# A change to a kernel

A Trainium2 kernel in raw Bass. Each change is traced through the code before it is run; then its result is given, and at the end why.

## The inputs

The reference program's inputs, by name, type and shape:

~~~text
L0_attn_a_h: float32 [8, 512, 128]
L0_attn_a_Wqvk: float32 [128, 384]
L0_attn_a_Wo: float32 [128, 128]
L0_attn_b_Wq: float32 [128, 128]
L0_attn_b_bq: float32 [128]
L0_attn_b_Wdown: float32 [128, 32]
L0_attn_b_bdown: float32 [32]
L0_attn_b_Wup: float32 [32, 256]
L0_attn_b_bup: float32 [256]
L0_attn_b_Wout: float32 [128, 128]
L0_attn_b_bout: float32 [128]
L0_ffn_gate_w: float32 [128, 24]
L0_ffn_gate_b: float32 [24]
L0_ffn_w1: float32 [24, 128, 512]
L0_ffn_b1: float32 [24, 512]
L0_ffn_w2: float32 [24, 512, 128]
L0_ffn_b2: float32 [24, 128]
~~~

## The kernel

This version passes the check below. Parts that the changes do not touch are left out, as marked.

~~~python
import math
from contextlib import ExitStack
import concourse.bass as bass
from concourse import mybir
F32 = mybir.dt.float32
BF16 = mybir.dt.bfloat16
I32 = mybir.dt.int32
ALU = mybir.AluOpType
ACT = mybir.ActivationFunctionType
AX = mybir.AxisListType
P = 128
D = 128
BATCH, SEQ = 8, 512
TILES = BATCH * SEQ // P
TPB = SEQ // P
H, HD = 16, 8
QUADS = H // 4
UNITS = BATCH * QUADS
STEPS = 10
# ... lines 20 to 22 left out
PT_SLOTS = 2 * STEPS
QS_RING, KT_RING, V_RING = 4, 4, 12
# ... lines 25 to 29 left out
HALF = 64
K48 = SLOTS * HD
LATENT = 32
NE, FF = 24, 512
FC = FF // P
GT = 4
TOKENS = TILES * P
REGION = TOKENS + P
DUMMY = NE * REGION
ROW_W = D + 2
STEP = 8
READ_AT = 4
WEIGHTS_AHEAD = 3
SPIN_TURNED, SPIN_QUERIES, SPIN_EXPS = 2, 2, 18
ROW_TILES = STEP * -(-((2 * TOKENS - NE) // P + NE) // STEP)
GROUPS = TILES // GT
CELLS = GROUPS * NE
HEAD = CELLS - NE - 1
EARLY_GROUPS = GROUPS - 2
# ... lines 49 to 54 stand in the diff
COMBINE_AT = [last_tile_of(0) + 6]
for g in range(1, GROUPS - 1):
    COMBINE_AT.append(max(last_tile_of(g) + 6, COMBINE_AT[-1] + (8 if g < 3 else 4)))
SEND_AT = [min(at + 12, ROW_TILES - 1) if g < GROUPS - 2 else ROW_TILES for g, at in enumerate(COMBINE_AT)]
W2_EXPERTS = 6
NOWHERE = 2 * 2 * TOKENS
def hybrid_layer(nc, h, Wqvk, Wo, gate_w, gate_b, w1, w2pack, b1, b2, Wq, bq, Wdown, bdown, Wup, bup, Wout, bout, out):
    ctx = ExitStack()
    with ctx:
# ... lines 64 to 69 left out
        X = sb("X", [P, TILES, D])
        NHALF = sb("NHALF", [P, GT])
        ONE = sb("ONE", [P, 1])
        IDF = sb("IDF", [P, P])
        IDB = sb("IDB", [P, P], BF16)
# ... lines 75 to 79 left out
        WO = sb("WO", [D, D])
# ... lines 81 to 90 left out
        V = sb("V", [P, V_RING, H, HD + 1])
# ... lines 92 to 95 left out
        OS = sb("OS", [P, 2, SEQ])
        RS = sb("RS", [P, 4 * TPB])
        WV = sb("WV", [P, TPB, D])
        WVT = sb("WVT", [D, TPB, P])
        XG = sb("XG", [P, 2, GT, 2, ROW_W])
        XGT = sb("XGT", [D, GT, P])
# ... lines 102 to 106 left out
        GW = sb("GW", [D, NE])
# ... lines 108 to 110 left out
        ONESB = sb("ONESB", [P, P], BF16)
# ... lines 112 to 121 left out
        IOTA_J = sb("IOTA_J", [ROW_TILES, 1])
# ... lines 123 to 125 left out
        MSK = sb("MSK", [P, GT, NE], BF16)
# ... lines 127 to 134 left out
        def scratch(sizes):
            at, pieces = 0, []
# ... lines 137 to 145 left out
        ERF = sb("ERF", [ROW_TILES, 2])
# ... lines 147 to 152 left out
        XI = sb("XI", [P, STEP, ROW_W])
        XI_I, XG_I = (x.bitcast(I32) for x in (XI[:, :, :], XG[:, :, :, :, :]))
        XIT = sb("XIT", [D, 2, P])
        weights = PT[:, :, :].rearrange("p s t -> p (s t)")
        in_keys = weights[:, 0:STEP * FF]
        W1 = in_keys.rearrange("p (a n) -> p a n", a=STEP)
        HT = QT[:, :, :, :, :].rearrange("p a g s t -> p (a g s t)").bitcast(F32).rearrange("p (a c t) -> p a c t", a=2, c=FC)
# ... lines 160 to 207 left out
        e_tables = sem("e_tables")
        f_load = [sem(f"f_load{i}") for i in range(STEP)]
        f_xiT = sem("f_xiT")
        f_xit = sem("f_xit")
        f_up = sem("f_up")
# ... lines 213 to 215 left out
        f_ys = [sem(f"f_ys{i}") for i in range(STEP)]
# ... lines 217 to 267 left out
        banks = [ps(f"bank{i}", [P, SEQ]) for i in range(8)]
# ... lines 269 to 271 left out
        psG = banks[7]
# ... lines 273 to 279 left out
        psXI, psH, psY = banks[0:2], banks[2:4], (banks[4], banks[6])
# ... lines 281 to 303 left out
        max_done = sem("max_done")
# ... lines 305 to 308 left out
        exp_done = sem("exp_done")
        pv_done = sem("pv_done")
# ... lines 311 to 329 left out
        def routed(n):
            return not isinstance(n, int) or 0 <= n < TILES // GT
# ... lines 332 to 349 left out
        def ffn_consts_pool(pool):
# ... lines 351 to 355 left out
            pool.memset(XI[:, :, :], 0.0).then_inc(f_const, 1)
# ... lines 357 to 362 left out
            pool.iota(DEST[:, :, :], pattern=[[P, TILES], [TOKENS, 2]], base=0, channel_multiplier=1).then_inc(f_const, 1)
# ... lines 364 to 366 left out
            pool.iota(XI_I[:, :, D + 1], pattern=[[0, STEP]], base=NOWHERE, channel_multiplier=0).then_inc(f_const, 1)
            pool.memset(DE[:, NE - 1:CELLS - 1:NE], float(1 - NE)).then_inc(f_const, 1)
            pool.memset(DE[:, CELLS - 1:CELLS], 0.0).then_inc(f_const, 1)
        def empty_rows(sp, ph, c):
# ... lines 371 to 376 left out
            if c == GROUPS // 2 - 1:
                sp.dma_start(places[:, TOKENS:REGION, :].rearrange("e p w -> p e w")[:, 0:NE],
                             XI[:, 0:1, :].broadcast_to([P, NE, ROW_W])).then_inc(f_empty[c], 16)
                if ph == 0:
                    sp.dma_start(rows_in[DUMMY:DUMMY + P, :], XI[:, 0, :]).then_inc(f_empty[c], 16)
# ... lines 382 to 393 left out
        def tiles_at(x, T, count=1):
# ... lines 395 to 456 left out
        def route_normalize(act, n, par, T0, t):
            if t == 0:
                wait(act, r_scat[par], 16 * GT * (n - par))
                act.wait_ge(r_rstd, n + 1)
            a = act.activation(XG[:, par, t, 0, 0:D], row_at(X, T0 + t), ACT.Identity, scale=RSG[:, t:t + 1],
                               bias=SHG[:, t:t + 1])
            if t == GT - 1:
                a.then_inc(r_xg, 1)
        def route_numbers(pool, n, par, T0):
            wait(pool, r_scat[par], 16 * GT * (n - par))
            pool.tensor_copy(XG_I[:, par, :, :, D + 1], tiles_at(DEST, T0, GT)).then_inc(r_number, 1)
# ... lines 468 to 475 stand in the diff
        def route_copy(act, n):
            act.wait_ge(r_xT, n + 1)
            act.activation(XGT[:, :, :], psG[:, :].rearrange("p (t c) -> p t c", t=GT), ACT.Copy).then_inc(r_xTc, 1)
# ... lines 479 to 481 left out
        def route_logits(pe, n):
            pe.wait_ge(r_xTc, n + 1)
            for t in range(GT):
                mm = pe.matmul(psG[:, t * NE:(t + 1) * NE], XGT[:, t, :], GW[:, :], start=True, stop=True)
            mm.then_inc(r_lg, 1)
        def linker(dve, done, base):
            count = [0]
            def link(ins):
                count[0] += 1
                ins.then_inc(done, 1)
                dve.wait_ge(done, base + count[0])
# ... lines 493 to 497 left out
        def route_top(dve, n, i):
            k = 0 if i < 7 else 1
            wait(dve, r_link, R_LINKS * n + i)
            if i == 0:
                dve.wait_ge(r_lg, n + 1)
                a = dve.tensor_tensor(LG[:, :, :], psG[:, 0:GT * NE].rearrange("p (t e) -> p t e", e=NE), over_t(GB[:, :]), ALU.add)
            if i in (1, 7):
                a = dve.tensor_reduce(TOP[:, k, :], LG[:, :, :], AX.X, ALU.max)
            if i in (2, 8):
                a = dve.tensor_tensor(CAND[:, :, :], LG[:, :, :], over_e(TOP[:, k, :]), ALU.is_lt)
            if i in (3, 9):
                a = dve.scalar_tensor_tensor(CAND[:, :, :], CAND[:, :, :], float(NE), over_t(IOTA_E[:, :]), ALU.mult, ALU.add)
            if i in (4, 10):
                a = dve.tensor_reduce(IDX[:, :], CAND[:, :, :], AX.X, ALU.min)
            if i in (5, 11):
                a = dve.tensor_tensor(O1H[k][:, :, :], over_t(IOTA_E[:, :]), over_e(IDX[:, :]), ALU.is_equal)
            if i == 6:
                a = dve.scalar_tensor_tensor(LG[:, :, :], O1H[0][:, :, :], NEG, LG[:, :, :], ALU.mult, ALU.add)
            if i == 7:
                a = dve.tensor_reduce(TOP2, LG[:, :, :], AX.X, ALU.max)
            a.then_inc(r_link, 1)
            if i == 8:
                dve.tensor_tensor(TDIF[:, :], TOP2, TOP[:, 0, :], ALU.subtract).then_inc(r_top, 1)
            if i == 11:
                dve.wait_ge(r_link, R_LINKS * n + 12)
                dve.tensor_tensor(MSK[:, :, :], O1H[0][:, :, :], O1H[1][:, :, :], ALU.add).then_inc(r_mask, 1)
# ... lines 524 to 529 left out
        def route_ranks(pe, n):
            pe.wait_ge(r_mask, n + 1)
            ranks = psG[:, GT * NE:(2 * GT + 1) * NE].rearrange("p (t e) -> p t e", e=NE)
            pe.matmul(ranks[:, 0:GT], UT[:, :], MSK[:, :, :], start=True, stop=False, skip_group_check=True)
            for b in range(GT):
                mm = pe.matmul(ranks[:, b + 1:GT + 1], ONESB[:, :], MSK[:, b:b + 1, :].broadcast_to([P, GT - b, NE]),
                               start=False, stop=(b == GT - 1), skip_group_check=True)
            mm.then_inc(r_rank, 1)
        def route_rows(dve, n, par, i):
            wait(dve, r_link, R_LINKS * n + 12 + min(i, 3))
            before, after = (RUNS[:, n % GROUPS + more, :] for more in range(2))
            if i == 0:
                dve.wait_ge(r_rank, n + 1)
                ranks = psG[:, GT * NE:2 * GT * NE].rearrange("p (t e) -> p t e", e=NE)
                dve.tensor_tensor(CAND[:, :, :], ranks, over_t(before), ALU.add)
                dve.tensor_tensor(RANKS[:, :, :], ranks, over_t(before), ALU.add).then_inc(r_link, 1)
                dve.wait_ge(r_exp, n + 1)
                dve.tensor_scalar(EXP1[:, :], EXPD[:, :], 1.0, None, ALU.add).then_inc(r_g1, 1)
            if i == 1:
                dve.tensor_tensor(after, before, psG[:, 2 * GT * NE:(2 * GT + 1) * NE], ALU.add)
                dve.tensor_tensor(O1H[0][:, :, :], O1H[0][:, :, :], CAND, ALU.mult)
                c = dve.tensor_tensor(O1H[1], O1H[1], RANKS[:, :, :], ALU.mult)
                c.then_inc(r_link, 1)
                dve.wait_ge(r_g1, n + 1)
                dve.reciprocal(XG[:, par, :, 0, D], EXP1[:, :]).then_inc(r_g2, 1)
            if i == 2:
                for k in range(2):
                    c = dve.tensor_reduce(POSF[:, :, k], O1H[k][:, :, :], AX.X, ALU.add)
                c.then_inc(r_link, 1)
                dve.wait_ge(r_g2, n + 1)
                dve.tensor_tensor(XG[:, par, :, 1, D], EXPD[:, :], XG[:, par, :, 0, D], ALU.mult).then_inc(r_gate, 1)
            if i == 3:
                dve.tensor_copy(POS[:, par, :, :], POSF[:, :, :]).then_inc(r_pos, 1)
# ... lines 563 to 566 left out
        def keep_scaled(act, n, T0, tiles=range(GT)):
            act.wait_ge(r_more, n - GROUPS + 1)
            for t in tiles:
                a = act.activation(row_at(X, T0 + t), row_at(X, T0 + t), ACT.Identity, scale=RSG1[:, t:t + 1], bias=SHG[:, t:t + 1])
            if t == GT - 1:
                a.then_inc(r_xadd, 1)
        def route_keep(eng, n, par, T0):
            eng.tensor_tensor(tiles_at(X, T0, GT), tiles_at(X, T0, GT), XG[:, par, :, 0, 0:D], ALU.add).then_inc(r_xadd, 1)
# ... lines 575 to 586 left out
        def table_step(dve, ph, before):
            wait(dve, e_link, E_LINKS * ph + before)
            return slice(0, ROW_TILES), (lambda ins: ins.then_inc(e_link, 1))
# ... lines 590 to 623 left out
        def early_step(dve, ph, i):
            full, most, taken, begin = (x[ph] for x in (TFULL, TMOST, TTAKEN, TBEGIN))
            e = EARLY_CELLS
            if i == 0:
                if ph == 0:
                    dve.wait_ge(parts_done, 2 * UNITS)
                counts_to_tiles(dve, ph, 0, 0, 0, EARLY_GROUPS + 1)
            if 4 <= i < 7:
                counts_to_tiles(dve, ph, 3, i - 3, 0, EARLY_GROUPS + 1)
            if 10 <= i < 12:
                cell_places(dve, ph, 10, i - 10, most, 0, e)
            if 13 <= i < 16:
                passed_cells(dve, ph, 13, i - 13, 0, e, ERF[:, :])
            if i in (1, 2, 3, 7, 8, 9, 12, 16, 17, 18, 19, 20):
                rows, link = table_step(dve, ph, i - (i > 17))
            if i == 1:
                link(dve.tensor_scalar(TI[ph][:, e:e + NE], TK[ph][:, e:e + NE], 0.0, None, ALU.add))
            if i == 2:
                link(dve.tensor_scalar(TI[ph][:, e:e + NE], TI[ph][:, e:e + NE], 7, None, ALU.arith_shift_right))
            if i == 3:
                link(dve.tensor_copy(full, TI[ph][:, e:e + NE]))
            if i == 7:
                link(dve.tensor_tensor(most.rearrange("p (q e) -> p q e", e=NE),
                                       TK[ph][:, 0:e + NE].rearrange("p (q e) -> p q e", e=NE),
                                       full.unsqueeze(1).broadcast_to([ROW_TILES, EARLY_GROUPS + 1, NE]), ALU.min))
            if i == 8:
                link(dve.tensor_tensor(TN[ph][:, 0:e], most[:, NE:NE + e], most[:, 0:e], ALU.subtract))
            if i == 9:
                link(dve.tensor_tensor_scan(TEND[ph][:, 0:e], ones_over(e), TN[ph][:, 0:e], 0.0, ALU.mult, ALU.add))
            if i == 12:
                link(dve.memset(TV[ph][:, e:e + 1], float(DUMMY)))
            if i == 16:
                link(dve.tensor_tensor(ERF[:, 1:2], ERF[:, 1:2], TV[ph][:, 0:1], ALU.add))
            if i == 17:
                dve.scalar_tensor_tensor(ERF[:, 1:2], IOTA_J[:, :], float(P), ERF[:, 1:2], ALU.mult, ALU.add).then_inc(e_flat, 1)
            if i == 18:
                link(dve.tensor_tensor(begin, TEND[ph][:, 0:e], TN[ph][:, 0:e], ALU.subtract))
            if i == 19:
                link(dve.tensor_scalar(taken, TEND[ph][:, 0:e], float(EARLY), None, ALU.min))
            if i == 20:
                link(dve.scalar_tensor_tensor(taken, begin, float(EARLY), taken, ALU.min, ALU.subtract))
# ... lines 665 to 688 left out
        def tail_step(dve, ph, i):
# ... lines 690 to 701 left out
                link(dve.tensor_tensor_scan(TEND[ph][:, cells - 1:CELLS], ones_over(NE + 1), TN[ph][:, cells - 1:CELLS], 0.0,
                                            ALU.mult, ALU.add))
# ... lines 704 to 710 stand in the diff
            for i, out in enumerate(turned_tables(ph, late)):
                mm = pe.matmul(out, ERF[:, i:i + 1], IDF[0:ROW_TILES, 0:(ROW_TILES - EARLY if late else EARLY)],
                               start=True, stop=True)
            mm.then_inc(e_turned, 1)
        def whole_tables(dve, ph, late):
            experts, places = turned_tables(ph, late)
            at = slice(EARLY, ROW_TILES) if late else slice(0, EARLY)
            dve.wait_ge(e_turned, 2 * ph + late + 1)
            dve.tensor_scalar(EJ[:, at], experts, float(NE - 1), None, ALU.min)
# ... lines 720 to 768 stand in the diff
            def read(j0):
                eng.load(regs, table[0:1, j0:j0 + count])
                return [eng.snap(r, min_val=0, max_val=most) for r in regs]
            return read
        def read_ahead(eng, ph, name, *tables):
            readers = [[numbers(eng, f"{name}{h}_{i}_", table, most) for i, (table, most) in enumerate(tables)]
                       for h in range(2)]
            def read(c):
                if c == EARLY // STEP:
                    eng.wait_ge(e_tables, 2 * ph + 2)
                if c < ROW_TILES // STEP:
                    now[c % 2] = [r(STEP * c) for r in readers[c % 2]]
            return read
        def tile_number(j, i=0):
            return now[j // STEP % 2][i][j % STEP]
        def over_rows(body, read=None, back=READ_AT):
            if read:
                read(0)
            for j in range(ROW_TILES):
                if read and j % STEP == back:
                    read(j // STEP + 1)
                body(j, j % STEP)
        def per_buffer(ph, j, dmas):
            return 16 * dmas * (ph * (ROW_TILES // STEP) + j // STEP + 1)
        def sent_before(eng, ph, j, back):
            if j >= back or ph == 1:
                eng.wait_ge(f_ys[(j - back) % STEP], per_buffer(ph, j - back, 1))
# ... lines 796 to 798 left out
            eng.dma_start(arrived(g)[:, k, :, :],
                          rows_out_v[:, k, g * GT:(g + 1) * GT, :]).then_inc(f_yc[g], 16)
# ... lines 801 to 809 stand in the diff
                sp.dma_start(W1[:, u, :], w1[bass.ds(e, 1), :, :].rearrange("a p n -> (a p) n")).then_inc(f_load[u], 16)
            def load_rows(j, u):
# ... lines 812 to 822 stand in the diff
                if j in (0, EARLY):
                    for par in range(2):
# ... lines 825 to 830 stand in the diff
                load_weights(j, j % STEP)
            def send_tiles(T0, T1):
# ... lines 833 to 844 left out
            for j in range(ROW_TILES):
                if j % STEP == READ_AT and j // STEP + 1 != EARLY // STEP:
                    read(j // STEP + 1)
                if j == EARLY:
                    read(EARLY // STEP)
                body(j, j % STEP)
            for i in range(STEP):
                sp.wait_ge(f_ys[i], 16 * (ROW_TILES // STEP) * (ph + 1))
# ... lines 853 to 858 left out
            if ph == 1:
                for g in range(GROUPS - 1):
                    if SEND_AT[g] >= ROW_TILES:
                        send_tiles(g * GT, (g + 1) * GT)
                send_tiles(TILES - GT, TILES - 2)
                send_tiles(TILES - 2, TILES)
        def experts_pool(pool, ph):
            base = ph * ROW_TILES
            def body(j, u):
                last_group_pool(pool, ph, j)
                pool.wait_ge(f_y, base + j + 1)
                wait(pool, e_settled, base + j)
# ... lines 871 to 878 left out
            if ph == 0:
                for i in range(STEP):
                    pool.wait_ge(f_ys[i], 16 * (ROW_TILES // STEP))
                pool.memset(XI[:, :, :], 0.0).then_inc(f_refill, 1)
                pool.wait_ge(f_refill, 1)
                pool.iota(XI_I[:, :, D + 1], pattern=[[0, STEP]], base=NOWHERE, channel_multiplier=0).then_inc(f_refill, 1)
# ... lines 885 to 893 stand in the diff
                e = tile_number(j)
                act.wait_ge(f_up, base + j + 1)
                for c in range(FC):
                    a = act.activation(HT[:, u % 2, c, :], psH[u % 2][:, c * P:(c + 1) * P], ACT.Gelu,
                                       bias=B1[:, bass.ds(e * FC + c, 1)])
                a.then_inc(f_gelu, 1)
                last_group_act(act, ph, j)
            over_rows(gelu, read_ahead(act, ph, f"act_expert{ph}", (EJ, NE - 1)))
            if ph == 1:
# ... lines 903 to 919 stand in the diff
                    pe.wait_ge(f_y, base + j - 1)
                pe.wait_ge(f_gelu, base + j + 1)
                for c in range(FC):
                    mm = pe.matmul(psY[u % 2][:, 0:D], HT[:, u % 2, c, :],
                                   W2[:, bass.ds(e, 1), c * D:(c + 1) * D].rearrange("p a d -> p (a d)"),
                                   start=(c == 0), stop=(c == FC - 1))
                mm.then_inc(f_down, 1)
# ... lines 927 to 943 stand in the diff
            if half == 0:
                dve.wait_ge(f_yc[g], 32 * (ph + 1))
            dve.tensor_tensor(y[:, 0], y[:, 0], y[:, 1], ALU.add).then_inc(f_ysum, 1)
        def add_to_tokens(dve, ph, g, half):
            dve.wait_ge(f_ysum, 2 * (ph * GROUPS + g) + half + 1)
            x = tiles_at(X, GT * g + 2 * half, 2)
# ... lines 950 to 960 stand in the diff
                dve.tensor_tensor(YB[:, u % 2, :], psY[u % 2][:, 0:D], B2R[:, bass.ds(e * D, D)], ALU.add).then_inc(f_biased, 1)
                sent_before(dve, ph, j, 4)
                dve.wait_ge(f_biased, base + j + 1)
# ... lines 964 to 970 stand in the diff
                    step = j - COMBINE_AT[g]
# ... lines 972 to 975 left out
                    if ph == 0 and g < 2:
# ... lines 977 to 980 left out
                        if step == 7:
# ... lines 982 to 989 stand in the diff
                    if g == GROUPS - 1 or COMBINE_AT[g] + step >= ROW_TILES:
                        combine(dve, ph, g, step)
        def over_eights(slot):
            for T in range(-3, EARLY_SLICE):
# ... lines 994 to 999 left out
        def attb_pool(pool):
# ... lines 1001 to 1008 left out
            def slot(T, s, g):
# ... lines 1010 to 1013 left out
                if s % GT == 3 and routed(g - 1):
                    route_power(pool, GROUPS + g - 1)
                if s % GT == 0 and routed(g - 2):
                    route_numbers(pool, GROUPS + g - 2, g % 2, GT * (g - 2))
                if s % GT == 1 and routed(g - 3):
                    route_settle(pool, GROUPS + g - 3)
                if s % GT > 0 and routed(g - 3):
# ... lines 1021 to 1026 left out
        def attb_pe(pe):
            def turn_in(T, s):
                pe.wait_ge(b_xs, T + 1)
                wait(pe, b_v, T - 1)
                pe.transpose(psP[s % 2][:, 0:P], XS[:, s % 2, :], IDF[:, :]).then_inc(b_xsT, 1)
# ... lines 1032 to 1044 left out
            def turn_out(T, s):
                pe.wait_ge(b_wv, T + 1)
                wait(pe, b_x, T)
                pe.transpose(psF[:, 0:P], BWV[:, s % 2, :], IDF[:, :]).then_inc(b_wvT, 1)
# ... lines 1049 to 1052 left out
            def total(T, s, half):
                if half == 0:
                    pe.wait_ge(b_p2, T + 1)
                    if T == 0:
                        pe.wait_ge(f_y, ROW_TILES)
                    wait(pe, b_wv, T - 1)
                for v in range(half * H // 2, (half + 1) * H // 2):
                    mm = pe.matmul(psS[s % 2][:, 0:D], IDF[:, :], PROD2[s % 2][:, v, :, :], start=(v == 0), stop=(v == H - 1))
                if half == 1:
                    mm.then_inc(b_sum, 1)
            def slot(T, s, g):
                if s % GT == 0 and routed(g - 3):
# ... lines 1065 to 1071 left out
                if s % GT == 1 and routed(g - 2):
# ... lines 1073 to 1078 left out
                    total(T - 1, (s - 1) % RING, 1)
                if exists(T + 3):
# ... lines 1081 to 1087 stand in the diff
            def turned_in(T, s):
                act.wait_ge(b_xsT, T + 1)
# ... lines 1090 to 1114 left out
            def slot(T, s, g):
                if s % GT == 0 and routed(g - 3):
                    route_exp(act, GROUPS + g - 3)
                if s % GT == 2 and routed(g - 2):
                    keep_scaled(act, GROUPS + g - 2, GT * (g - 2))
# ... lines 1120 to 1128 left out
                if s % GT == 1 and routed(g - 2):
# ... lines 1130 to 1134 left out
                if s % GT == 0 and routed(g - 2):
                    for t in range(GT):
                        route_normalize(act, GROUPS + g - 2, g % 2, GT * (g - 2), t)
                if s % GT == 1 and routed(g - 2):
# ... lines 1139 to 1142 left out
        def attb_dve(dve):
            def tile_at(x, T):
# ... lines 1145 to 1150 stand in the diff
                    dve.tensor_reduce(ATT[:, s % 2], PROD[:, s % 2], AX.X, ALU.add).then_inc(b_att, 1)
                if exists(T):
# ... lines 1153 to 1167 left out
                if exists(T - 2):
                    dve.wait_ge(b_sum, T - 1)
                    dve.wait_ge(b_rs, T - 1)
                    wait(dve, b_wvT, T - 3)
# ... lines 1172 to 1180 stand in the diff
                    for i in range(6):
                        group_stats(dve, GROUPS + g + 2, GT * (g + 2), g % 2, i)
                    add_eps(dve, GROUPS + g + 2, MEAN[:, g % 2 * GT:g % 2 * GT + GT, :], f_var, f_eps)
                if s % GT == 1 and routed(g - 1):
                    dve.wait_ge(b_x, GT * (g - 1) + 2)
                    route_stats(dve, GROUPS + g - 1, GT * (g - 1), 0)
                if s % GT == 2 and routed(g - 2):
                    for i in range(6):
                        route_top(dve, GROUPS + g - 2, i)
                if s % GT == 2 and routed(g - 1):
# ... lines 1191 to 1194 left out
                if s % GT == 0 and routed(g - 2):
                    keep_more(dve, GROUPS + g - 2)
# ... lines 1197 to 1210 stand in the diff
        def _(sp):
            def load_batch(b):
# ... lines 1213 to 1258 left out
        def _(pool):
            pool.memset(NHALF[:, :], -0.5).then_inc(const_a, 1)
            pool.memset(ONE[:, :], 1.0).then_inc(const_a, 1)
            pool.memset(IDF[:, :], 0.0).then_inc(const_a, 1)
# ... lines 1263 to 1268 left out
            for m in (IDF, IDB):
                pool.affine_select(out=m[:, :], in_=m[:, :], compare_op=ALU.not_equal, fill=1.0, base=0,
# ... lines 1271 to 1275 left out
            def mark(x, width, op, fill, base, step, by_row):
                pool.affine_select(out=x, in_=x, compare_op=op, fill=fill, base=base, pattern=[[step, width]],
# ... lines 1278 to 1327 left out
        def _(pe):
            def rows_of(j):
                return slice(HEADW * (j % 2), HEADW * (j % 2) + HEADW)
            def x_transpose(T):
# ... lines 1332 to 1336 left out
                pe.transpose(psM[:, 0:P], XN[:, :], IDF[:, :]).then_inc(xT_done, 1)
# ... lines 1338 to 1340 left out
            def transposes(src, done):
                for g in range(2):
                    for t in range(TPB):
                        mm = pe.transpose(psT[:, g, t, :], src[:, 4 * t + 2 * g:4 * t + 2 * g + 2, :], IDB[:, :])
                mm.then_inc(done, 1)
# ... lines 1346 to 1357 left out
            def mask(diagonals, rows, left, right, m, done):
                for half in range(2):
                    mm = pe.matmul(diagonals[:, :, HALF * half:HALF * half + HALF], left[rows, half, :],
                                   right[rows, :].unsqueeze(1).broadcast_to([HALF, m, HALF]), start=False,
                                   stop=(half == 1), skip_group_check=True)
                mm.then_inc(done, 1)
            def scoresA(n, u, k):
                bank = psA[n % 2]
                if k == 0:
                    pe.wait_ge(kT_copied, u + 1)
                wait(pe, max_done, n - 1)
# ... lines 1369 to 1379 left out
            def scoresB(m, u, k):
                bank = psB[m % 2]
                if k == 0:
                    pe.wait_ge(q2T_copied, u + 1)
                wait(pe, exp_done, m - 1)
# ... lines 1385 to 1390 left out
                for i, (j, t, at) in enumerate(parts):
                    rows = slice(HEADW * (j % 2), HEADW * (j % 2) + K48 + 2)
                    pe.matmul(bank[:, at:at + (TPB - t) * P], KT[rows, u % KT_RING, j // 2, t, :],
                              QT2[rows, u % 2, j // 2, t:TPB, :], start=(i == 0), stop=False, skip_group_check=True)
                mask(diagonals, rows_of(k), LB, RB, diagonals.shape[1], scoresB_done)
            def pv(u, piece):
                T0, slot0 = u // QUADS * TPB, u % 2 * STEPS
                pe.wait_ge(exp_done, STEPS * u + (4, 4, 8, 10)[piece])
# ... lines 1399 to 1401 left out
                for t, q0, q1 in (((0, 0, 256),), ((0, 256, 512),), ((1, 128, 512),), ((3, 384, 512), (2, 256, 512)))[piece]:
                    for j in range(4):
# ... lines 1404 to 1411 left out
                        mm = pe.matmul(psO[32 * j:32 * j + HD + 1, q0:q1], V[:, (T0 + t) % V_RING, 4 * (u % QUADS) + j, :], p_,
                                       start=(piece == 0), stop=(t == 2), skip_group_check=True)
                if piece == 3:
                    mm.then_inc(pv_done, 1)
            def o_transposes(u):
# ... lines 1417 to 1420 left out
                for t in range(TPB):
                    mm = pe.transpose(psM[:, t * P:(t + 1) * P], OS[:, u % 2, t * P:(t + 1) * P], IDF[:, :])
                mm.then_inc(oT_done, 1)
            def wv_transposes(b):
                pe.wait_ge(wv_done, QUADS * (b + 1))
                for t in range(TPB):
                    mm = pe.transpose(psM[:, t * P:(t + 1) * P], WV[:, t, :], IDF[:, :])
                mm.then_inc(wvT_done, 1)
            def out_project(b):
                pe.wait_ge(wvT_copied, b + 1)
                for t in range(TPB):
                    mm = pe.matmul(psM[:, t * P:(t + 1) * P], WVT[:, t, :], WO[:, :], start=True, stop=True)
                mm.then_inc(wo_done, 1)
            def slot(n, u, k):
                if unit(u):
                    scoresA(n, u, k)
                if 0 <= n - LAG < STEPS * UNITS:
                    scoresB(n - LAG, (n - LAG) // STEPS, (n - LAG) % STEPS)
# ... lines 1439 to 1456 left out
                for g, j in routes(n):
                    if j == TURN_J:
                        route_transpose(pe, g, g % 2)
                    if j == LOGITS_J:
# ... lines 1461 to 1468 stand in the diff
                    pe.wait_ge(xn_done, T + 1)
                    pe.transpose(psM[:, T * P:(T + 1) * P], WV[:, T, :], IDF[:, :]).then_inc(xT_done, 1)
                pe.wait_ge(w_in, 32)
                for T in range(TPB):
                    pe.wait_ge(xT_copied, T + 1)
                    pe.matmul(banks[T][:, 0:3 * D], WVT[:, T, :], WQ[:, :], start=True, stop=True).then_inc(qkv_done, 1)
# ... lines 1475 to 1485 left out
            pe.wait_ge(b_x, TILES)
            experts_pe(pe, 1)
        @block.scalar
        def _(act):
# ... lines 1490 to 1492 left out
            def qkv_copy(T, bank):
# ... lines 1494 to 1496 left out
                act.activation(QK[:, b % 2, :, :, T % TPB, :],
                               bank[:, :].rearrange("p (i q c) -> p i q c", i=4, q=QUADS)[:, 0:3:2], ACT.Copy).then_inc(qk_copied, 1)
                act.activation(V[:, T % V_RING, :, 0:HD], bank[:, D:2 * D].rearrange("p (h d) -> p h d", h=H),
                               ACT.Copy).then_inc(v_copied, 1)
            def first_batch():
# ... lines 1502 to 1510 left out
                for T in range(TPB):
                    qkv_copy(T, banks[T])
# ... lines 1513 to 1518 left out
            def exps(m, u, k):
                if k == 0:
                    wait(act, pv_done, u - 1)
                act.wait_ge(scoresB_done, m + 1)
                act.activation(PT[:, m % PT_SLOTS, :], psB[m % 2][:, :], ACT.Exp, scale=float(D) ** -0.5).then_inc(exp_done, 1)
            def o_copy(u):
                act.wait_ge(pv_done, u + 1)
# ... lines 1526 to 1530 left out
            def slot(n, u, k):
                if 0 <= n - LAG < STEPS * UNITS:
                    exps(n - LAG, (n - LAG) // STEPS, (n - LAG) % STEPS)
# ... lines 1534 to 1561 left out
        def _(dve):
# ... lines 1563 to 1565 left out
            def maxes(n, u, k):
                bank, par = psA[n % 2], u % 2
                dve.wait_ge(scoresA_done, n + 1)
                if k < 4:
                    a = dve.tensor_reduce(NM[:, par, 3, k:k + 1], bank[:, :], AX.X, ALU.max, negate=True)
                elif k < 8:
                    a = dve.tensor_reduce(PX[:, par, k - 4, :], bank[:, :].rearrange("p (m t) -> p m t", m=4), AX.X, ALU.max)
                else:
                    a = dve.tensor_reduce(NM[:, par, 1, k - 8:4:2], bank[:, :].rearrange("p (m t) -> p m t", m=2), AX.X, ALU.max,
                                          negate=True)
                a.then_inc(max_done, 1)
            def m_parts(u):
                par, qs = u % 2, QS[:, u % QS_RING]
                m = NM[:, par].rearrange("p t h -> p (t h)")
                dve.wait_ge(max_done, STEPS * (u + 1))
# ... lines 1581 to 1607 left out
            def slot(n, u, k):
# ... lines 1609 to 1618 left out
                for g in range(2, GROUPS):
                    j = n - STEPS * (4 * g - 9)
# ... lines 1621 to 1627 left out
                for g, j in routes(n):
# ... lines 1629 to 1631 left out
                        route_stats(dve, g, GT * g, STATS_J[j])
                    if j in TOP_J:
# ... lines 1634 to 1644 stand in the diff
            dve.memset(LT[LATENT:LATENT + 1, :, :], 1.0).then_inc(b_const, 1)
            dve.wait_ge(x_in[0], 16)
# ... lines 1647 to 1659 left out
            for i in range(6):
                route_stats(dve, GROUPS - 1, TILES - GT, i)
# ... lines 1662 to 1665 left out
def kernel(**inputs):
# ... lines 1667 to 1672 left out
    given = {
# ... lines 1674 to 1679 left out
        "w2pack": w2.reshape(NE, FC, P, D).transpose(0, 2, 1, 3).reshape(NE, P, FC * D),
        "b1": b1.reshape(NE, FC, P).transpose(2, 0, 1).reshape(P, NE * FC),
# ... lines 1682 to 1702 left out
~~~

## The check

Each version is built for the chip and then run in the instruction-level simulator with its race detector on. The run must end, and the outputs must be finite and agree with the reference within bounds. A version can fail by a data race, a semaphore race, a deadlock, NaN or inf, wrong values, a read of memory that it has not written, or a refusal by the build. The simulator fills memory that was never written with NaN and refuses most reads of bytes that still belong to an earlier tile.

## Change 1, to the kernel above

~~~diff
--- before.py
+++ after.py
@@ -49,6 +49,7 @@
 EARLY = STEP * (-(-(2 * EARLY_GROUPS * GT * P - NE * (P - 1)) // P) // STEP)
 EARLY_CELLS = EARLY_GROUPS * NE
 EARLY_SLOT, EARLY_SLICE = 345, 4 * GROUPS + 5
+FIRST_TURNS, FIRST_COPIES, FIRST_UP = 339, 341, 341
 def last_tile_of(g):
     return max((2 * (g + 1) * GT * P + NE * (P - 1)) // P, EARLY + NE) - 1
 FETCH_AT = [last_tile_of(g) + STEP + 2 * g * (g < 3) for g in range(GROUPS - 1)]
@@ -468,8 +469,6 @@
         def route_transpose(pe, n, par):
             pe.wait_ge(r_xg, n + 1)
             wait(pe, r_pos, n)
-            if n == EARLY_GROUPS:
-                pe.wait_ge(e_tables, 1)
             for t in range(GT):
                 mm = pe.transpose(psG[:, t * P:(t + 1) * P], XG[:, par, t, 0, 0:D], IDF[:, :])
             mm.then_inc(r_xT, 1)
@@ -704,7 +703,7 @@
             if i == 11:
                 dve.tensor_tensor(ERF[:, :], ERF[:, :], ERB[:, :], ALU.add).then_inc(e_flat, 1)
         def turned_tables(ph, late):
-            bank, at = (banks[0], 0) if (ph, late) == (1, 0) else (psG, 0)
+            bank, at = (psG, 0) if late else (banks[0], 0)
             return [bank[0:1, at + i * P:at + i * P + (ROW_TILES - EARLY if late else EARLY)] for i in range(2)]
         def turn_tables(pe, ph, late):
             pe.wait_ge(e_flat, 2 * ph + late + 1)
@@ -720,49 +719,54 @@
             dve.tensor_scalar(RJ[:, at], places, float(DUMMY), None, ALU.min).then_inc(e_tables, 1)
         def last_group_pe(pe, ph, j):
             n = GROUPS * (ph + 1) - 1
-            if j == 0:
+            if j == 4:
                 route_transpose(pe, n, 1)
-            if j == 2:
+            if j == 6:
                 route_logits(pe, n)
-            if j == 9:
+            if j == 10:
                 route_ranks(pe, n)
-            if j == 17:
+            if j == 16:
                 turn_tables(pe, ph, 1)
         def last_group_act(act, ph, j):
             n = GROUPS * (ph + 1) - 1
-            if j == 0:
+            if ph == 0 and j in (2, 3):
+                for t in (2 * j - 4, 2 * j - 3):
+                    route_normalize(act, n, 1, TILES - GT, t)
+            if j == 4:
                 route_copy(act, n)
-            if j == 1:
+            if j == 6:
                 route_second(act, n, 1)
-            if ph == 1 and 2 <= j < 2 + GT:
-                keep_scaled(act, n, TILES - GT, (j - 2,))
+            if ph == 1 and 7 <= j < 7 + GT:
+                keep_scaled(act, n, TILES - GT, (j - 7,))
         def last_group_dve(dve, ph, j):
             n = GROUPS * (ph + 1) - 1
-            for i in ((0, 1, 2), (3, 4, 5), (6, 7), (8,), (9,), (10,), (11,), (12,), (13, 14, 15))[j] if j < 9 else ():
+            if j == 0:
+                for i in (18, 19, 20):
+                    early_step(dve, ph, i)
+            for i in {1: (0, 1, 2), 2: (3, 4, 5), 3: (6, 7, 8), 4: (9, 10, 11), 5: (12, 13, 14, 15)}.get(j, ()):
                 head_step(dve, ph, i)
-            if 2 <= j < 8:
-                route_top(dve, n, 2 * (j - 2))
-                route_top(dve, n, 2 * (j - 2) + 1)
-            for i in {9: (0,), 10: (1,), 11: (2, 3)}.get(j, ()):
+            if 6 <= j < 9:
+                for i in range(4 * (j - 6), 4 * (j - 6) + 4):
+                    route_top(dve, n, i)
+            for i in {10: (0, 1), 11: (2, 3)}.get(j, ()):
                 route_rows(dve, n, 1, i)
-            if 12 <= j < 16:
-                for i in range(3 * (j - 12), 3 * (j - 12) + 3):
+            if 12 <= j < 15:
+                for i in range(4 * (j - 12), 4 * (j - 12) + 4):
                     tail_step(dve, ph, i)
-            if j == 17:
+            if j == 16:
                 whole_tables(dve, ph, 1)
         LAST_SENDS = {12: ((0, 0), (0, 1)), 13: ((1, 0),), 14: ((1, 1), (2, 0)), 15: ((2, 1),), 16: ((3, 0), (3, 1))}
         def last_group_pool(pool, ph, j):
             n = GROUPS * (ph + 1) - 1
-            if j == 7:
+            if j == 8:
                 route_power_of_e(pool, n)
-            if ph == 0 and j == 4:
-                route_keep(pool, GROUPS - 2, 0, GT * (GROUPS - 2))
             if j == 12:
                 route_settle(pool, n)
             if j in LAST_SENDS:
                 route_send(pool, n, 1, LAST_SENDS[j])
-            if ph == 0 and j == 22:
-                route_keep(pool, GROUPS - 1, 1, GT * (GROUPS - 1))
+            if ph == 0 and j in (28, 30):
+                g = GROUPS - 2 + (j == 30)
+                route_keep(pool, g, g % 2, GT * g)
         now = {}
         def numbers(eng, name, table, most, count=STEP):
             regs = [eng.alloc_register(f"{name}{u}") for u in range(count)]
@@ -801,9 +805,7 @@
         def experts_sp(sp, ph):
             base = ph * ROW_TILES
             sp.wait_ge(e_tables, 2 * ph + 1)
-            if ph == 0:
-                sp.wait_ge(pv_done, UNITS - 1)
-            else:
+            if ph == 1:
                 sp.wait_ge(b_prod, 4 * TILES)
             def load_weights(j, u):
                 e = tile_number(j, 0)
@@ -812,11 +814,13 @@
                 r = tile_number(j, 1)
                 sp.dma_start(XI[:, u, :], rows_in[bass.ds(r, P), :]).then_inc(f_load[u], 16)
             def load(j, u):
-                if j in (0, EARLY):
+                if j in (1, EARLY):
                     for i in range(j, j + WEIGHTS_AHEAD):
                         ask_for_weights(i)
-                if j + WEIGHTS_AHEAD < EARLY or EARLY <= j < ROW_TILES - WEIGHTS_AHEAD:
+                if 0 < j < EARLY - WEIGHTS_AHEAD or EARLY <= j < ROW_TILES - WEIGHTS_AHEAD:
                     ask_for_weights(j + WEIGHTS_AHEAD)
+                if j == 0 and ph == 1:
+                    ask_for_weights(0)
                 sent_before(sp, ph, j, STEP)
                 if j == 0:
                     emptied(sp, ph, GROUPS // 2 - 1)
@@ -825,6 +829,9 @@
                         groups = GROUPS // 2 * ph + (EARLY_GROUPS if j == 0 else GROUPS) // 2
                         sp.wait_ge(r_scat[par], 16 * 2 * GT * groups)
                 load_rows(j, u)
+                if j == 0 and ph == 0:
+                    sp.wait_ge(pv_done, UNITS - 1)
+                    ask_for_weights(0)
             def ask_for_weights(j):
                 if j >= STEP:
                     sp.wait_ge(f_up, base + j - STEP + 1)
@@ -885,9 +892,6 @@
         def experts_act(act, ph):
             base = ph * ROW_TILES
             act.activation(WARM[:, :], ONE[:, :], ACT.Gelu)
-            if ph == 0:
-                for t in range(GT):
-                    route_normalize(act, GROUPS - 1, 1, TILES - GT, t)
             act.wait_ge(e_tables, 2 * ph + 1)
             act.wait_ge(w2_in, 16 * (NE // W2_EXPERTS + 1))
             def gelu(j, u):
@@ -903,17 +907,21 @@
                 for i in range(STEP):
                     act.wait_ge(f_ys[i], 16 * (ROW_TILES // STEP) * (ph + 1))
                 fetch(act, ph, GROUPS - 1, 1)
+        def turn(pe, ph, j, u):
+            pe.wait_ge(f_load[u], per_buffer(ph, j, 2))
+            pe.transpose(psXI[u % 2][:, 0:P], XI[:, u, 0:D], IDF[:, :]).then_inc(f_xiT, 1)
+        def up(pe, ph, j, u):
+            pe.wait_ge(f_xit, ph * ROW_TILES + j + 1)
+            for c in range(FC):
+                mm = pe.matmul(psH[u % 2][:, c * P:(c + 1) * P], W1[:, u, c * P:(c + 1) * P], XIT[:, u % 2, :],
+                               start=True, stop=True)
+            mm.then_inc(f_up, 1)
+        def first_turns(pe, ph):
+            pe.wait_ge(e_tables, 2 * ph + 1)
+            turn(pe, ph, 0, 0)
+            turn(pe, ph, 1, 1)
         def experts_pe(pe, ph):
             base = ph * ROW_TILES
-            def turn(j, u):
-                pe.wait_ge(f_load[u], per_buffer(ph, j, 2))
-                pe.transpose(psXI[u % 2][:, 0:P], XI[:, u, 0:D], IDF[:, :]).then_inc(f_xiT, 1)
-            def up(j, u):
-                pe.wait_ge(f_xit, base + j + 1)
-                for c in range(FC):
-                    mm = pe.matmul(psH[u % 2][:, c * P:(c + 1) * P], W1[:, u, c * P:(c + 1) * P], XIT[:, u % 2, :],
-                                   start=True, stop=True)
-                mm.then_inc(f_up, 1)
             def down(j, u):
                 e = tile_number(j)
                 if j + 1 >= ROW_TILES:
@@ -927,17 +935,14 @@
             def body(j, u):
                 last_group_pe(pe, ph, j)
                 if j + 1 < ROW_TILES:
-                    up(j + 1, (u + 1) % STEP)
+                    up(pe, ph, j + 1, (u + 1) % STEP)
                 if j + 2 < ROW_TILES:
-                    turn(j + 2, (u + 2) % STEP)
+                    turn(pe, ph, j + 2, (u + 2) % STEP)
                 down(j, u)
-            if ph == 0:
-                pe.wait_ge(max_done, STEPS * UNITS)
-            pe.wait_ge(e_tables, 2 * ph + 1)
             pe.wait_ge(w2_in, 16 * (NE // W2_EXPERTS + 1))
-            turn(0, 0)
-            turn(1, 1)
-            up(0, 0)
+            if ph == 1:
+                first_turns(pe, 1)
+                up(pe, 1, 0, 0)
             over_rows(body, read_ahead(pe, ph, f"pe_expert{ph}", (EJ, NE - 1)))
         def add_fetched(dve, ph, g, half):
             y = arrived(g)[:, :, 2 * half:2 * half + 2]
@@ -950,11 +955,11 @@
             dve.tensor_tensor(x, x, arrived(g)[:, 0, 2 * half:2 * half + 2], ALU.add).then_inc(f_done, 1)
         def combine(dve, ph, g, step):
             (add_fetched, add_to_tokens)[step % 2](dve, ph, g, step // 2)
+        def xi_copy(dve, ph, j, u):
+            dve.wait_ge(f_xiT, ph * ROW_TILES + j + 1)
+            dve.tensor_copy(XIT[:, u % 2, :], psXI[u % 2][:, 0:P]).then_inc(f_xit, 1)
         def experts_dve(dve, ph):
             base = ph * ROW_TILES
-            def xi_copy(j, u):
-                dve.wait_ge(f_xiT, base + j + 1)
-                dve.tensor_copy(XIT[:, u % 2, :], psXI[u % 2][:, 0:P]).then_inc(f_xit, 1)
             def gated(j, u):
                 e = tile_number(j)
                 dve.wait_ge(f_down, base + j + 1)
@@ -964,7 +969,7 @@
                 dve.tensor_scalar(Y[:, u % 4, :], YB[:, u % 2, :], XI[:, u, D:D + 1], None, ALU.mult).then_inc(f_y, 1)
             def body(j, u):
                 if j + 2 < ROW_TILES:
-                    xi_copy(j + 2, (u + 2) % STEP)
+                    xi_copy(dve, ph, j + 2, (u + 2) % STEP)
                 gated(j, u)
                 last_group_dve(dve, ph, j)
                 for g in range(GROUPS - 1):
@@ -982,8 +987,9 @@
                             add_eps(dve, GROUPS + g, MEAN[:, g * GT:(g + 1) * GT, :], f_var, f_eps)
             dve.wait_ge(b2_in, 16)
             dve.wait_ge(e_tables, 2 * ph + 1)
-            xi_copy(0, 0)
-            xi_copy(1, 1)
+            if ph == 1:
+                xi_copy(dve, 1, 0, 0)
+                xi_copy(dve, 1, 1, 1)
             over_rows(body, read_ahead(dve, ph, f"dve_expert{ph}", (EJ, NE - 1)))
             for g in range(GROUPS):
                 for step in range(4):
@@ -1081,7 +1087,7 @@
                     keys(T + 3, (s + 3) % RING)
                 if s % GT == 1 and routed(g - 2):
                     route_logits(pe, GROUPS + g - 2)
-                if T == EARLY_SLICE - 3:
+                if T == 4 * GROUPS + 1:
                     turn_tables(pe, 1, 0)
             over_eights(slot)
         def attb_act(act):
@@ -1145,6 +1151,9 @@
                 return x[:, bass.ds(T, 1), :].rearrange("p a d -> p (a d)")
             def slot(T, s, g):
                 V = (s - 1) % RING
+                if T == 4 * GROUPS:
+                    for i in range(4):
+                        route_rows(dve, 2 * GROUPS - 3, 1, i)
                 if exists(T):
                     dve.wait_ge(b_prod, 4 * (T + 1))
                     wait(dve, b_ex, T - 1)
@@ -1172,9 +1181,17 @@
                     dve.tensor_tensor(BWV[:, s % 2, :].rearrange("p (h d) -> p h d", h=H),
                                       psS[s % 2][:, 0:D].rearrange("p (h d) -> p h d", h=H),
                                       ARS[:, s % 2, :].unsqueeze(2).broadcast_to([P, H, HD]), ALU.mult).then_inc(b_wv, 1)
-                if s % GT == 0 and routed(g - 3):
+                if s % GT == 0 and routed(g - 3) and T != 4 * GROUPS:
                     for i in range(4):
                         route_rows(dve, GROUPS + g - 3, (g - 3) % 2, i)
+                if T == 4 * GROUPS:
+                    for i in range(9):
+                        early_step(dve, 1, i)
+                if T == 4 * GROUPS + 1:
+                    for i in range(9, 18):
+                        early_step(dve, 1, i)
+                if T == 4 * GROUPS + 2:
+                    whole_tables(dve, 1, 0)
                 if s % GT == 1 and 2 <= g + 2 < GROUPS:
                     dve.wait_ge(f_done, 2 * (g + 3))
                     dve.wait_ge(b_xs, max(GT * (g + 1), 0))
@@ -1197,14 +1214,6 @@
                 if s % GT == 3 and routed(g - 2):
                     for i in range(6, 12):
                         route_top(dve, GROUPS + g - 2, i)
-                if T == EARLY_SLICE - 5:
-                    for i in range(11):
-                        early_step(dve, 1, i)
-                if T == EARLY_SLICE - 4:
-                    for i in range(11, 21):
-                        early_step(dve, 1, i)
-                if T == EARLY_SLICE - 2:
-                    whole_tables(dve, 1, 0)
             over_eights(slot)
             dve.wait_ge(b_x, TILES)
         @block.sync
@@ -1461,8 +1470,14 @@
                         route_logits(pe, g)
                     if j == RANKS_J:
                         route_ranks(pe, g)
-                    if g == EARLY_GROUPS - 1 and j == 51:
+                    if g == EARLY_GROUPS - 1 and j == 63:
+                        pe.wait_ge(max_done, STEPS * UNITS)
                         turn_tables(pe, 0, 0)
+                if n == FIRST_TURNS:
+                    first_turns(pe, 0)
+                if n == FIRST_UP:
+                    pe.wait_ge(exp_done, STEPS * UNITS)
+                    up(pe, 0, 0, 0)
             def first_batch():
                 pe.wait_ge(const_ready, 2)
                 for T in range(TPB):
@@ -1634,11 +1649,14 @@
                         route_top(dve, g, TOP_J[j])
                     if j in ROWS_J:
                         route_rows(dve, g, g % 2, ROWS_J[j])
-                    if g == EARLY_GROUPS - 1 and 43 <= j < 50:
-                        for i in range(3 * (j - 43), 3 * (j - 43) + 3):
+                    if g == EARLY_GROUPS - 1 and 51 <= j < 60:
+                        for i in range(2 * (j - 51), 2 * (j - 51) + 2):
                             early_step(dve, 0, i)
-                    if g == EARLY_GROUPS - 1 and j == 53:
+                    if g == EARLY_GROUPS - 1 and j == 64:
                         whole_tables(dve, 0, 0)
+                if n == FIRST_COPIES:
+                    xi_copy(dve, 0, 0, 0)
+                    xi_copy(dve, 0, 1, 1)
             dve.memset(ZB[:, :], 0.0).then_inc(zeros_in, 1)
             dve.memset(psO[:, :], 0.0).then_inc(const_v, 1)
             dve.memset(V[:, :, :, HD], 1.0).then_inc(const_v, 1)
~~~

### Trace

1. Hunks in order.
- Constants: slots 339, 341, 341.
- `route_transpose`: loses its `e_tables` wait at group 6.
- `turned_tables`: both early turns use banks[0], late ones psG (bank 7).
- `last_group_*`: new j schedule; `route_normalize` for group 7 enters ACT rows 2 and 3; `route_keep` goes to rows 28 and 30.
- `experts_sp`: XI row 0 loads before the `pv_done` wait; W1 asks are rearranged.
- `experts_act`: early normalization removed.
- `turn`, `up`, `first_turns`, `xi_copy`: hoisted (psXI, psH, XIT, f_xiT, f_xit, f_up).
- `attb_pe` and `attb_dve`: phase 1 early tables move to T=32, 33, 34; group 13's rows go to the top of T=32.
- Phase 0 slots: early steps at j=51..59, turn at 63, table read at 64; first turns, copies and up in the attention tail.

2. Constants. TILES=32, GROUPS=8, EARLY_GROUPS=6, UNITS=32. For EARLY, 6144-3048=3096, which rounds up to 25 tiles, and 8*(25//8)=24. WEIGHTS_AHEAD=3.

3. Is each weight tile asked for once? Phase 0, j=0: rows 0, `pv_done`>=31, then weight 0. j=1: `range(1, 4)` gives 1, 2, 3, then `ask_for_weights(4)`. j=2 gives 5. j=20 gives 23, since 20<21. j=21 to 23 ask nothing. j=24 asks 24, 25, 26, then 27. Phase 1 asks 0 at j=0. The set is complete and without repeats. Both DMAs of a buffer still count 32, so `per_buffer(ph, j, 2)` is met only by both.

4. May W1 be written while `pv` reads PT? W1 covers 8*512 elements, PT slots 0..7. Unit 31 uses `slot0 = u % 2 * STEPS` = 10. `pv_done` 31 ends unit 30 and every even unit. Weight 0 follows that wait, and weight 1 comes later on the same SP queue. Closed.

5. Can XI row 0 load too early? `emptied(sp, ph, GROUPS // 2 - 1)` and both `r_scat` waits (16*2*4*3=384) stand before `load_rows`. Could group 6's sends supply part of 384? `route_normalize` and `route_numbers` at n=6 wait for 16*4*6=384 before the buffer is refilled, so its sends come later. The count is not ambiguous.

6. Bank 0 in phase 0. Previously psG carried the early tables, hence the removed wait at group 6. With banks[0], psG is untouched by them. Are earlier readers of bank 0 finished? `pe.wait_ge(max_done, STEPS * UNITS)` covers the DVE score reads, taking psA as the bank 0 and 1 user (its binding is left out). Then DVE reads the tables and `first_turns` waits `e_tables`>=1 before transposing into banks[0] and banks[1]. This write after read is ordered.

7. Can that `max_done` wait hang? It needs DVE's slot 319, hence PE's `scoresA` 319 issued earlier than the wait. The place of j=63 for group 5 depends on `routes(n)`, left out. Group 6's ranks and rows must fit below slot 345, 40 slots after group 5's, which fits a start near 260 and the turn near 323. That is an estimate. Whether `routes` still yields j=63 and 64 is not visible either.

8. First-row chain. PE 339: turn 0 needs f_load[0]=32, turn 1 needs f_load[1]=32. SP needs `e_tables` 1 (DVE j=64, near 324), scatters of groups 0..5 and unit 30's `pv`; none visibly needs PE beyond 339. At 341 DVE copies turns 0 and 1. PE at 341 waits `exp_done`=320, then f_xit=1, and writes psH[0]. DVE's two copies wait only for turns already issued at 339. No cycle appears. `experts_pe` then starts with body 0: up(1), turn(2), down(0). Turn 2 reuses psXI[0]; `up(pe, ph, 1, 1)` waits f_xit 2, so copy 0 is done. XIT[0] is rewritten by copy 2, behind f_xiT 3, which follows up(0) on PE in order.

9. HT aliases QT. ACT gelu 0 waits f_up 1, after `exp_done` 320 and after the earlier `max_done` wait on PE, so QT's score readers are past.

10. Early table steps. j=51..59 yields pairs 0..17. Step 17 increments `e_flat`, and steps 18 to 20 wait `i - (i > 17)` = 17, 18, 19 links. They run in experts row 0, before head steps 0..15 in rows 1..5. Turned ERF does not depend on 18 to 20; `begin` and `taken` are not read by the turn. Head and tail order after them is kept. Scratch layout is left out.

11. Last group. ACT rows 2 and 3 give t=0,1 and 2,3; t=3 increments r_xg; PE row 4 transposes; ACT row 4 copies; PE row 6 makes logits; DVE rows 6, 7, 8 run top 0..11. Pool row 8 wants r_top, made by DVE row 8 after `gated(8)`, which needs only send 4, already issued by Pool. PE row 10 waits r_mask from DVE row 8. DVE row 10 needs r_rank and r_exp, both upstream. Rows 12..14 do tail 0..11. PE row 16 turns into psG after e_flat, behind DVE's last rank reads. DVE row 16 reads it, and row 20's read-ahead wants e_tables 2. No wait points forward.

12. ACT row 3 needs f_up 4, PE body 2; PE body 4 then waits r_xg. So the moved normalization cannot block PE's own supplier.

13. `route_keep` in rows 28 and 30: g=6 uses XG parity 0, g=7 parity 1, and r_xadd keeps its order 6, 7. First COMBINE_AT is 47+6=53, so a consumer of X for those groups is later. Phase 0 sends of group 7 read XG too, and shared reads do no harm. XG is next overwritten in phase 1, on ACT after every f_ys; Pool issued both keeps long before those sends. The wait on r_xadd itself is left out.

14. Phase 1, T=32: n=13, parity 1, equal to the old `GROUPS + g - 3` with g=8, and the old call is excluded by `T != 4 * GROUPS`. Ranks come from PE's T=32 start, masks from DVE's T=31. `after` is RUNS[6], written before early step 0 with a link wait between. At T=33 steps 9..17 follow b_wv for tile 31; PE T=33 waits e_flat 3 last in its slot, and DVE T=34 reads. PE's slot 33 needs DVE only up to b_wv, issued before the steps. Bank 0's user in attb is left out; e_flat trails DVE's last psS read.

15. Forecast. No printed line gives a fault. The riskiest new access is the PE write of the tables and first transposes into banks 0 and 1 during the attention tail, closed by `pe.wait_ge(max_done, STEPS * UNITS)` and `pe.wait_ge(e_tables, 2 * ph + 1)`. What remains is slot placement through the unseen `routes` and bank bindings, where a miss would most likely be a hang or a race. A pass is expected.

Verdict before the run: it passes the check (chance of passing: 73 in 100).

### Result

The version passed the check.

## Why change 1 passed

A near version deadlocked:

~~~text
DeadlockException: Deadlock detected!
simulate(): machine quiescent with 8 timeline(s) still parked — deadlock:
  Core 0: PE waits for SP, SP waits for PE.
  Core 0: PE is stuck at I-11128 (Matmult, kernel.py:912): f_load3 (Sem149) is 16 and must be >= 32. SP I-268 (DMACopy, kernel.py:812) would add 16, but comes 1 instruction after I-32881, where SP is stuck; 40 more instructions would add to it.
  Core 0: SP is stuck at I-32881 (FusedRegOps, just before kernel.py:812): f_up (Sem156) is 3 and must be >= 4. PE I-11162 (Matmult, kernel.py:916) would add 1, but comes 12 instructions after I-11128, where PE is stuck; 172 more instructions would add to it.
[cut]
~~~

From that version to this one:

~~~diff
--- before.py
+++ after.py
@@ -816,5 +816,5 @@
             def load(j, u):
                 if j in (1, EARLY):
-                    for i in range(j, j + WEIGHTS_AHEAD - (j == 1)):
+                    for i in range(j, j + WEIGHTS_AHEAD):
                         ask_for_weights(i)
                 if 0 < j < EARLY - WEIGHTS_AHEAD or EARLY <= j < ROW_TILES - WEIGHTS_AHEAD:
~~~

The weight schedule could easily have broken. `turn` waits for `per_buffer(ph, j, 2)`, so each buffer needs 32 per round: one row load and one weight load.

The new `load` starts the weights in row 1. `range(j, j + WEIGHTS_AHEAD)` asks for 1, 2 and 3, and the next test asks for 4. Rows 2 to 20 ask for 5 to 23. Row 24 resumes with 24, 25, 26 and 27, and later rows continue to 87. Weight 0 is asked for in row 0: after the `pv_done` wait in phase 0, before the row load in phase 1. None is missed or repeated.

The near version's `- (j == 1)` shortens the range to 1 and 2, while the second test still asks for 4, so weight 3 is never loaded. Only row load 3 arrives, hence `f_load3` is 16 against 32. PE has issued `up` for 0, 1 and 2, so `f_up` is 3. SP in row 8 asks for weight 11, whose wait is 11 - 8 + 1 = 4. That weight would add 16 to the same buffer, but it lies behind SP's wait.

The deciding rule comes from the code: every tile's two loads must be issued before its `turn` wait can be met. The message confirms the cycle.

The trace in hindsight. The forecast was right. Step 3 decided it: its list 1, 2, 3, 4, then 5 to 23, then 24 to 27 is exactly what the near version breaks.

Step 13's "on ACT after every f_ys" is unproven: the printed ACT waits on `f_ys` stand under `if ph == 1:`, so phase 0 must be ordered by other lines.

Step 7 guessed the slot placement from the unseen `routes`. Step 6 took the psA binding, step 11 the source of `r_exp`, step 13 the wait on `r_xadd`, and step 14 bank 0's user, from left-out lines. The pass settles these doubts for the simulated run, not for the chip. Step 15 named banks 0 and 1 as the riskiest place, while the near run failed at the weight schedule.

To carry over. When a prefetch prologue moves to another row, list the indices that the prologue and the steady test ask for, through the first and last rows. Check that each appears once before the wait that counts it.
